# A change to a kernel

A Trainium2 kernel in Tile for eight cores. Each change is traced through the code before it is run; then its result is given, and at the end why.

## The inputs

From the reference program:

~~~python
kernel_name = 'mk_metaformer_d1_conv_nhwc256_f90abe'
~~~

The reference program's inputs, by name, type and shape, before any split over the cores:

~~~text
x: bfloat16 [4, 64, 64, 256]
L0_conv_kernel: bfloat16 [3, 3, 256, 256]
L0_conv_bias: bfloat16 [256]
L0_conv_offset_kernel: bfloat16 [3, 3, 256, 27]
L0_conv_offset_bias: bfloat16 [27]
L0_ffn_router_w: bfloat16 [8, 256]
L0_ffn_w1: bfloat16 [8, 256, 256]
L0_ffn_b1: bfloat16 [8, 256]
L0_ffn_w2: bfloat16 [8, 256, 256]
L0_ffn_b2: bfloat16 [8, 256]
~~~

## The kernel

This version passes the check below.

~~~python
import numpy as np
import concourse.bass as bass
from concourse import mybir
from concourse.libnrt import PhysicalAddress, get_dma_mask_from_physical, logical_to_physical_core_id
from concourse.masks import make_identity
F32 = mybir.dt.float32
BF16 = mybir.dt.bfloat16
FP16 = mybir.dt.float16
I32 = mybir.dt.int32
I16 = mybir.dt.int16
ALU = mybir.AluOpType
ACT = mybir.ActivationFunctionType
AX = mybir.AxisListType
NG = 16
NE = 8
Y_LIM = 4.5
X_LIM = 5.5
def input_shard_spec():
    return {"x": (("core_a", "core_b"), None, None, None)}
def _tables():
    p = np.arange(128)
    c4, r = (p % 64) % 4, p // 64
    k = np.arange(9)
    base = np.zeros((128, 2, 9), np.float32)
    base[:, 0, :] = (r - 0.5)[:, None] + (k // 3 - 1)[None, :]
    base[:, 1, :] = (c4 - 1.5)[:, None] + (k % 3 - 1)[None, :]
    wc = np.zeros((128, 2), np.float32)
    wc[:, 0] = (p % 40) // 4 - 4.5
    wc[:, 1] = 4 * (p // 40) + p % 4 - 5.5
    msk = np.ones((2, 128, 20), np.float32)
    msk[0, :, 0:2] = 0.0
    msk[1, :, 18:20] = 0.0
    org = np.zeros((2, 128, 2, 16), np.float32)
    for hh in range(2):
        org[hh, :, 0, :] = 32 * hh + 2 * np.arange(16)[None, :]
        org[hh, :, 1, :] = (4 * ((p % 64) // 4))[:, None]
    return base, wc, msk, org
def kernel(tc, ins, outs):
    nc = tc.nc
    V, S, T, G, SP = nc.vector, nc.scalar, nc.tensor, nc.gpsimd, nc.sync
    x, out = ins["x"], outs[0]
    pid = nc.partition_id()
    h = pid % 2
    base_np, wc_np, msk_np, org_np = _tables()
    base_d = nc.inline_tensor(base_np, name="t_base")
    wc_d = nc.inline_tensor(wc_np, name="t_wc")
    msk_d = nc.inline_tensor(msk_np, name="t_msk")
    org_d = nc.inline_tensor(org_np, name="t_org")
    from contextlib import ExitStack
    with ExitStack() as st:
        cp = st.enter_context(tc.tile_pool(name="const", bufs=1))
        sp = st.enter_context(tc.tile_pool(name="small", bufs=2))
        dp = st.enter_context(tc.tile_pool(name="dram", bufs=1, space=bass.MemoryType.DRAM))
        pp = st.enter_context(tc.tile_pool(name="psum", bufs=1, space=bass.MemoryType.PSUM))
        wp = st.enter_context(tc.tile_pool(name="work", bufs=2))
        xpad = dp.tile([18, 40, 4, 256], BF16, name="xpad")
        co = dp.tile([NG, 3, 128, 9], FP16, name="co")
        cbd = dp.tile([4, NE * 512], BF16, name="cbd")
        xfull = dp.tile([4096, 256], BF16, name="xfull")
        X = cp.tile([128, 20, 256], BF16, name="X")
        xf = x[0]
        def rows(r0, n):
            return xf[bass.ds(r0, n), :, :].rearrange("(i r) c d -> (r c) i d", r=2)
        SP.dma_start(out=X[:, 0:2, :], in_=rows(28 * h, 4))
        SP.dma_start(out=X[:, 2:6, :], in_=rows(32 * h, 8))
        SP.dma_start(out=X[:, 6:10, :], in_=rows(32 * h + 8, 8))
        SP.dma_start(out=X[:, 10:14, :], in_=rows(32 * h + 16, 8))
        SP.dma_start(out=X[:, 14:18, :], in_=rows(32 * h + 24, 8))
        SP.dma_start(out=X[:, 18:20, :], in_=rows(28 * h + 32, 4))
        msk = cp.tile([128, 20], F32, name="msk")
        S.dma_start(out=msk[:], in_=msk_d[bass.ds(h, 1), :, :].rearrange("o p i -> (o p) i"))
        Wof = cp.tile([128, 18, 27], BF16, name="Wof")
        S.dma_start(out=Wof[:], in_=ins["L0_conv_offset_kernel"].rearrange("a b (h p) f -> p (a b h) f", p=128))
        ob = cp.tile([1, 27], BF16, name="ob")
        S.dma_start(out=ob[:], in_=ins["L0_conv_offset_bias"].rearrange("(o f) -> o f", o=1))
        base = cp.tile([128, 2, 9], F32, name="base")
        S.dma_start(out=base[:], in_=base_d[:, :, :])
        wcs = cp.tile([128, 2], F32, name="wcs")
        S.dma_start(out=wcs[:], in_=wc_d[:, :])
        cb_ = cp.tile([128, 256], BF16, name="cb_")
        S.dma_start(out=cb_[:], in_=ins["L0_conv_bias"].rearrange("(o f) -> o f", o=1).broadcast_to([128, 256]))
        b1r = cp.tile([16, 128], BF16, name="b1r")
        S.dma_start(out=b1r[:], in_=ins["L0_ffn_b1"].rearrange("e (h p) -> (e h) p", p=128))
        b2 = cp.tile([8, 256], BF16, name="b2")
        S.dma_start(out=b2[:], in_=ins["L0_ffn_b2"][:, :])
        rwr = cp.tile([8, 256], BF16, name="rwr")
        S.dma_start(out=rwr[:], in_=ins["L0_ffn_router_w"][:, :])
        ident = cp.tile([128, 128], BF16, name="ident")
        make_identity(nc, ident[:])
        ones = cp.tile([1, 128], BF16, name="ones")
        V.memset(ones[:], 1.0)
        onec = cp.tile([128, 1], BF16, name="onec")
        V.memset(onec[:], 1.0)
        zer = cp.tile([40, 4 * 256], BF16, name="zer")
        V.memset(zer[:], 0.0)
        G.dma_start(out=xpad[0].rearrange("r c d -> r (c d)"), in_=zer[:])
        G.dma_start(out=xpad[17].rearrange("r c d -> r (c d)"), in_=zer[:])
        nwc = cp.tile([128, 2], F32, name="nwc")
        Wc = cp.tile([128, 18, 256], BF16, name="Wc")
        w1 = cp.tile([128, NE, 2, 256], BF16, name="w1")
        w2 = cp.tile([128, NE, 2, 256], BF16, name="w2")
        b1 = cp.tile([128, 16], F32, name="b1")
        rw = cp.tile([128, 2, 8], BF16, name="rw")
        mhalf = cp.tile([128, 8], F32, name="mhalf")
        V.memset(mhalf[:], -0.5)
        def rsqrt_pool(var, n, eps, y):
            ve = sp.tile([128, n], F32, name=f"ve{n}")
            G.tensor_scalar(ve[:], var, eps, None, ALU.add)
            G.tensor_tensor(y, ve[:], mhalf[:, 0:n], ALU.pow)
        def rsqrt(var, n, eps, y):
            ve = sp.tile([128, n], F32, name=f"rs_ve{n}")
            V.tensor_scalar(ve[:], var, eps, None, ALU.add)
            ii = sp.tile([128, n], I32, name=f"rs_i{n}")
            V.tensor_scalar(ii[:], ve[:].bitcast(I32), 1, None, ALU.logical_shift_right)
            V.tensor_scalar(y.bitcast(I32), ii[:], -1.0, float(0x5F3759DF), ALU.mult, ALU.add)
            t = sp.tile([128, n], F32, name=f"rs_t{n}")
            for _ in range(3):
                V.tensor_tensor(t[:], y, y, ALU.mult)
                V.scalar_tensor_tensor(t[:], t[:], -0.5, ve[:], ALU.mult, ALU.mult)
                V.scalar_tensor_tensor(y, t[:], 1.5, y, ALU.add, ALU.mult)
        def layer_norm_tiles(src, dst, n, eps, mask):
            mv = sp.tile([128, n, 2], F32, name=f"mv{n}")
            for i in range(n):
                bs = sp.tile([128, 6], F32, name="bs")
                V.bn_stats(bs[:], src[:, i, :])
                V.bn_aggr(mv[:, i, :], bs[:])
            rstd = sp.tile([128, n], F32, name=f"rstd{n}")
            rsqrt(mv[:, :, 1], n, eps, rstd[:])
            if mask is not None:
                V.tensor_tensor(rstd[:], rstd[:], mask, ALU.mult)
            for i in range(n):
                V.tensor_scalar(dst[:, i, :], src[:, i, :], mv[:, i, 0:1], rstd[:, i:i + 1], ALU.subtract, ALU.mult)
        p1 = tc.tile_pool(name="p1", bufs=1)
        p1s = p1.__enter__()
        xnT = p1s.tile([128, 3, 2, 36, 64], BF16, name="xnT")
        G.memset(xnT[:, 0, :, :, 0:1], 0.0)
        G.memset(xnT[:, 2, :, :, 63:64], 0.0)
        cot = cp.tile([128, NG, 3, 9], FP16, name="cot")
        far = cp.tile([128, 4, 2], F32, name="far")
        xns, pos = {}, {}
        TS = [(0, 5), (5, 10), (10, 15), (15, 20)]
        GS = [(0, 2), (2, 7), (7, 12), (12, 16)]
        mvs, rss, nms = {}, {}, {}
        def a_st(ch):
            t0, t1 = TS[ch]
            n = t1 - t0
            mv = mvs[ch] = sp.tile([128, n, 2], F32, name="mvA")
            bs = sp.tile([128, n, 6], F32, name="bsA")
            for i in range(n):
                V.bn_stats(bs[:, i, :], X[:, t0 + i, :])
            for i in range(n):
                V.bn_aggr(mv[:, i, :], bs[:, i, :])
            rs = rss[ch] = sp.tile([128, n], F32, name="rsA")
            rsqrt_pool(mv[:, :, 1], n, 1e-6, rs[:])
            G.tensor_tensor(rs[:], rs[:], msk[:, t0:t1], ALU.mult)
        def a_xn(ch):
            t0, t1 = TS[ch]
            n, mv, rs = t1 - t0, mvs[ch], rss[ch]
            xn = xns[ch] = p1s.tile([128, n, 256], BF16, name="xn", tag="xn", bufs=3)
            nv = n if ch == 0 else 3
            if nv < n:
                nm = sp.tile([128, n], F32, name="nmA")
                V.scalar_tensor_tensor(nm[:], mv[:, :, 0], -1.0, rs[:], ALU.mult, ALU.mult)
            for i in range(nv):
                V.tensor_scalar(xn[:, i, :], X[:, t0 + i, :], mv[:, i, 0:1], rs[:, i:i + 1], ALU.subtract, ALU.mult)
            for i in range(nv, n):
                S.activation(xn[:, i, :], X[:, t0 + i, :], ACT.Identity, bias=nm[:, i:i + 1], scale=rs[:, i:i + 1])
        def a_xs(ch):
            for i in range(*TS[ch]):
                SP.dma_start(out=xpad[1:17, 2 * i].rearrange("q c d -> q (c d)"), in_=xns[ch][0:64, i - TS[ch][0], :])
        def a_xw(ch):
            for i in range(*TS[ch]):
                G.dma_start(out=xpad[1:17, 2 * i + 1].rearrange("q c d -> q (c d)"), in_=xns[ch][64:128, i - TS[ch][0], :])
        def a_rows(ch):
            tiles = [i for i in range(*TS[ch]) if 1 <= i <= 18]
            return tiles, 2 * tiles[0] - 2, 2 * tiles[-1]
        def a_tp(ch):
            xn = xns[ch]
            tiles, ro, re = a_rows(ch)
            for hh in range(2):
                pt = pp.tile([128, len(tiles), 128], BF16, name="pt", tag="cv", bufs=2)
                for m, i in enumerate(tiles):
                    T.transpose(pt[:, m, :], xn[:, i - TS[ch][0], 128 * hh:128 * hh + 128], ident[:])
                S.copy(xnT[:, 1, hh, ro:re, :], pt[:].rearrange("p n (r c) -> p (n r) c", r=2))
        def a_sh(ch):
            _, ro, re = a_rows(ch)
            for hh in range(2):
                src = xnT[:, 1, hh, ro:re, :]
                V.tensor_copy(xnT[:, 0, hh, ro:re, 1:64], src[:, :, 0:63])
                V.tensor_copy(xnT[:, 2, hh, ro:re, 0:63], src[:, :, 1:64])
        def a_off(ch):
            g0, g1 = GS[ch]
            po = pos[ch] = pp.tile([128, g1 - g0, 27], F32, name="po", tag="ph2", bufs=2)
            for g in range(g0, g1):
                T.matmul(po[:, g - g0, :], lhsT=ones[:], rhs=ob[:], start=True, stop=False)
                n = 0
                for k in range(9):
                    for hh in range(2):
                        n += 1
                        r0 = 2 * g + k // 3 + 1
                        T.matmul(po[:, g - g0, :], lhsT=xnT[:, k % 3, hh, r0:r0 + 2, :], rhs=Wof[:, 2 * k + hh, :],
                                 start=False, stop=(n == 18))
        def a_co(ch):
            g0, g1 = GS[ch]
            m, po = g1 - g0, pos[ch]
            th = sp.tile([128, m, 9], F32, name=f"th{m}")
            S.activation(th[:], po[:, :, 18:27], ACT.Tanh, scale=0.5)
            V.tensor_tensor(cot[:, g0:g1, 0:2, :], po[:, :, 0:18].rearrange("p g (k a) -> p g a k", a=2),
                            base[:].rearrange("p (o a) k -> p o a k", o=1).broadcast_to([128, m, 2, 9]), ALU.add)
            V.tensor_scalar(cot[:, g0:g1, 2, :], th[:], 0.5, 0.5, ALU.mult, ALU.add)
            SP.dma_start(out=co[g0:g1].rearrange("g a p k -> p (g a) k"), in_=cot[:, g0:g1].rearrange("p g a k -> p (g a) k"))
            ab = sp.tile([128, m, 2, 9], FP16, name=f"ab{m}")
            V.tensor_scalar(ab[:].bitcast(I16), cot[:, g0:g1, 0:2, :].bitcast(I16), 0x7FFF, None, ALU.bitwise_and)
            V.tensor_reduce(far[:, ch, :], ab[:].rearrange("p g a k -> p a g k"), axis=AX.XY, op=ALU.max)
        Ss, wins, cobs = {}, {}, {}
        def fetch(g):
            cob = cobs[g] = wp.tile([128, 3, 1152], FP16, name="cob", bufs=5)
            SP.dma_start(out=cob[0:120].rearrange("p a t -> p (a t)"), in_=bass.AP(co.tensor, co[g].offset, [[0, 120], [1, 3456]]))
            win = wins[g] = wp.tile([120, 16, 256], BF16, name="win", bufs=4)
            for d in range(3):
                SP.dma_start(out=win[40 * d:40 * d + 40],
                             in_=xpad[d:d + 16, 2 * g:2 * g + 10].rearrange("q r c d -> (r c) q d"))
        def weights(g):
            cob = cobs[g][0:120]
            S.activation(cob[:, 1], cob[:, 1], ACT.Abs, bias=nwc[0:120, 1:2])
            V.tensor_scalar(cob[:, 0], cob[:, 0, :], wcs[0:120, 0:1], None, ALU.subtract)
            V.tensor_scalar(cob[:, 0].bitcast(I16), cob[:, 0].bitcast(I16), 0x7FFF, None, ALU.bitwise_and)
            V.tensor_scalar(cob[:, 1], cob[:, 1], 1.0, 1.0, ALU.min, ALU.subtract)
            V.tensor_scalar(cob[:, 0], cob[:, 0], 1.0, 1.0, ALU.min, ALU.subtract)
            G.tensor_tensor(cob[:, 0], cob[:, 0], cob[:, 2], ALU.mult)
        def weights2(g):
            cob = cobs[g][0:120]
            V.tensor_tensor(cob[:, 1], cob[:, 1], cob[:, 0], ALU.mult)
            Ss[g] = cob[:, 1].rearrange("p (r j c k) -> p r j c k", r=2, j=16, c=4)
        bils = {}
        def hats(g, fill=lambda: None):
            win, Sv = wins[g], Ss[g]
            bil = bils[g] = wp.tile([128, 2, 9, 128], BF16, name="bil", bufs=2)
            j0 = 0
            for nj in (6, 5, 5):
                for hh in range(2):
                    ph = pp.tile([128, 512], F32, name="ph", bufs=4)
                    ov = ph[:, 0:72 * nj].rearrange("p (k r j c) -> p r j c k", k=9, r=2, j=nj)
                    for jj in range(nj):
                        T.matmul(ov[:, :, jj], lhsT=win[:, j0 + jj, 128 * hh:128 * hh + 128],
                                 rhs=Sv[:, :, j0 + jj], start=True, stop=True)
                    bo = bil[:, hh].rearrange("p k (r q) -> p (k r) q", r=2)[:, :, 4 * j0:4 * (j0 + nj)]
                    src = ph[:, 0:72 * nj].rearrange("p (k q) -> p k q", q=4 * nj)
                    if hh == 1 and j0 < 11:
                        V.tensor_copy(bo, src)
                    else:
                        S.copy(bo, src)
                    if hh == 1 and j0 < 11:
                        fill()
                j0 += nj
        def far_samples():
            with tc.tile_pool(name="slow", bufs=1) as fp, tc.tile_pool(name="slow2", bufs=2) as f2:
                org = fp.tile([128, 2, 16], F32, name="org")
                SP.dma_start(out=org[:], in_=org_d[bass.ds(h, 1)].rearrange("o p a g -> (o p) a g"))
                with tc.For_i(0, 16, 1) as it:
                    xi = f2.tile([128, 2, 256], BF16, name="xi")
                    SP.dma_start(out=xi[:], in_=xf[bass.ds(it * 4, 4), :, :].rearrange("(i r) c d -> (r c) i d", r=2))
                    xo = f2.tile([128, 2, 256], BF16, name="xo")
                    layer_norm_tiles(xi, xo, 2, 1e-6, None)
                    SP.dma_start(out=xfull[bass.ds(it * 256, 256), :].rearrange("(i p) d -> p i d", p=128), in_=xo[:])
                shp = [128, 16, 9]
                ft = lambda nm: fp.tile(shp, F32, name=nm)
                W, inw, pos = [[None] * 2, [None] * 2], [[None] * 2, [None] * 2], [[None] * 2, [None] * 2]
                for a, (sh, lo, hi) in enumerate(((0.5, -4.0, 5.0), (1.5, -4.0, 7.0))):
                    u, f0, tmp = ft(f"u{a}"), ft(f"f{a}"), ft(f"tmp{a}")
                    V.tensor_scalar(u[:], cot[:, :, a, :], 100.0, -100.0, ALU.min, ALU.max)
                    V.tensor_scalar(u[:], u[:], sh, None, ALU.add)
                    V.tensor_scalar(f0[:], u[:], -0.5, None, ALU.add)
                    V.tensor_scalar(f0[:], f0[:], 12582912.0, None, ALU.add)
                    V.tensor_scalar(f0[:], f0[:], -12582912.0, None, ALU.add)
                    for c in range(2):
                        if c:
                            V.tensor_scalar(f0[:], f0[:], 1.0, None, ALU.add)
                        w, iw, ps = ft(f"w{a}{c}"), ft(f"iw{a}{c}"), ft(f"ps{a}{c}")
                        V.tensor_tensor(w[:], u[:], f0[:], ALU.subtract)
                        V.tensor_scalar(tmp[:], w[:], -1.0, None, ALU.mult)
                        V.tensor_tensor(w[:], w[:], tmp[:], ALU.max)
                        V.tensor_scalar(w[:], w[:], -1.0, 1.0, ALU.mult, ALU.add)
                        V.tensor_scalar(w[:], w[:], 0.0, None, ALU.max)
                        V.tensor_scalar(iw[:], f0[:], lo, None, ALU.is_ge)
                        V.tensor_scalar(tmp[:], f0[:], hi, None, ALU.is_le)
                        V.tensor_tensor(iw[:], iw[:], tmp[:], ALU.mult)
                        V.tensor_tensor(ps[:], f0[:], org[:, a, :].rearrange("p (g o) -> p g o", o=1).broadcast_to(shp), ALU.add)
                        V.tensor_scalar(tmp[:], ps[:], 0.0, None, ALU.is_ge)
                        V.tensor_tensor(w[:], w[:], tmp[:], ALU.mult)
                        V.tensor_scalar(tmp[:], ps[:], 63.0, None, ALU.is_le)
                        V.tensor_tensor(w[:], w[:], tmp[:], ALU.mult)
                        V.tensor_scalar(ps[:], ps[:], 0.0, 63.0, ALU.max, ALU.min)
                        W[a][c], inw[a][c], pos[a][c] = w, iw, ps
                wt = fp.tile([128, 16, 36], F32, name="wt")
                ix = fp.tile([128, 16, 36], I32, name="ix")
                tq = ft("tq")
                for cy in range(2):
                    for cx in range(2):
                        sl = slice(9 * (2 * cy + cx), 9 * (2 * cy + cx) + 9)
                        V.tensor_tensor(tq[:], inw[0][cy][:], inw[1][cx][:], ALU.mult)
                        V.tensor_scalar(tq[:], tq[:], -1.0, 1.0, ALU.mult, ALU.add)
                        V.tensor_tensor(tq[:], tq[:], W[0][cy][:], ALU.mult)
                        V.tensor_tensor(tq[:], tq[:], W[1][cx][:], ALU.mult)
                        V.tensor_tensor(wt[:, :, sl], tq[:], cot[:, :, 2, :], ALU.mult)
                        V.scalar_tensor_tensor(tq[:], pos[0][cy][:], 64.0, pos[1][cx][:], ALU.mult, ALU.add)
                        V.tensor_copy(ix[:, :, sl], tq[:])
                with tc.For_i(0, 16, 1) as it:
                    wg = f2.tile([128, 36], F32, name="wg")
                    V.tensor_copy(wg[:], wt[:, bass.ds(it, 1), :].rearrange("p o q -> p (o q)"))
                    ig = f2.tile([128, 36], I32, name="ig")
                    V.tensor_copy(ig[:], ix[:, bass.ds(it, 1), :].rearrange("p o q -> p (o q)"))
                    pc = pp.tile([128, 256], F32, name="pcs", tag="cv", bufs=2)
                    for k in range(9):
                        acc = None
                        for c in range(4):
                            q = 9 * c + k
                            gt = f2.tile([128, 256], BF16, name="gt")
                            G.indirect_dma_start(out=gt[:], out_offset=None, in_=xfull[:, :],
                                                 in_offset=bass.IndirectOffsetOnAxis(ap=ig[:, q:q + 1], axis=0))
                            na = f2.tile([128, 256], F32 if c < 3 else BF16, name="ac" if c < 3 else "acb")
                            if c == 0:
                                V.tensor_scalar(na[:], gt[:], wg[:, q:q + 1], None, ALU.mult)
                            else:
                                V.scalar_tensor_tensor(na[:], gt[:], wg[:, q:q + 1], acc[:], ALU.mult, ALU.add)
                            acc = na
                        ptf = pp.tile([128, 2, 128], BF16, name="ptf", tag="cv", bufs=2)
                        for hh in range(2):
                            T.transpose(ptf[:, hh, :], acc[:, 128 * hh:128 * hh + 128], ident[:])
                        sm = f2.tile([128, 2, 128], BF16, name="sm")
                        V.tensor_copy(sm[:], ptf[:])
                        for hh in range(2):
                            T.matmul(pc[:], lhsT=sm[:, hh, :], rhs=Wc[:, 2 * k + hh, :],
                                     start=(k == 0 and hh == 0), stop=(k == 8 and hh == 1))
                    xg = X[:, bass.ds(it + 2, 1), :].rearrange("p o d -> p (o d)")
                    V.tensor_tensor(xg, xg, pc[:], ALU.add)
        ms = st.enter_context(tc.manual_schedule())
        for k in range(3):
            SP.dma_start(out=Wc[:, 6 * k:6 * k + 6, :], in_=ins["L0_conv_kernel"][k].rearrange("b (h p) f -> p (b h) f", p=128))
        a_st(0)
        a_st(1)
        a_xn(0)
        a_xs(0)
        a_xw(0)
        a_tp(0)
        a_st(2)
        a_xn(1)
        a_xs(1)
        a_xw(1)
        a_tp(1)
        a_sh(0)
        a_off(0)
        a_st(3)
        a_xn(2)
        a_tp(2)
        a_co(0)
        fetch(0)
        fetch(1)
        a_xs(2)
        a_xw(2)
        a_sh(1)
        a_off(1)
        G.tensor_scalar(nwc[:], wcs[:], -1.0, None, ALU.mult)
        a_xn(3)
        a_xs(3)
        a_xw(3)
        a_tp(3)
        a_sh(2)
        a_off(2)
        a_sh(3)
        a_off(3)
        a_co(1)
        fetch(2)
        weights(0)
        a_co(2)
        weights2(0)
        a_co(3)
        fm = sp.tile([128, 2], F32, name="fm")
        V.tensor_reduce(fm[:], far[:].rearrange("p c a -> p a c"), axis=AX.X, op=ALU.max)
        fy = sp.tile([128, 1], F32, name="fy")
        V.tensor_scalar(fy[:], fm[:, 0:1], X_LIM - Y_LIM, None, ALU.add)
        fb = sp.tile([128, 1], BF16, name="fb")
        V.tensor_tensor(fy[:], fy[:], fm[:, 1:2], ALU.max)
        V.tensor_scalar(fb[:], fy[:], X_LIM, None, ALU.is_gt)
        pf = pp.tile([1, 256], F32, name="pf", tag="cv", bufs=2)
        T.matmul(pf[:, 0:1], lhsT=onec[:], rhs=fb[:], start=True, stop=True)
        fi = sp.tile([1, 1], I32, name="fi")
        V.tensor_copy(fi[:], pf[:, 0:1])
        pt = pp.tile([128, 3, 16], BF16, name="ptb", tag="cv", bufs=2)
        T.transpose(pt[:, 0, 0:16], b1r[:], ident[0:16, 0:16])
        T.transpose(pt[:, 1, 0:8], rwr[:, 0:128], ident[0:8, 0:8])
        T.transpose(pt[:, 2, 0:8], rwr[:, 128:256], ident[0:8, 0:8])
        V.tensor_copy(b1[:], pt[:, 0, :])
        V.tensor_copy(rw[:], pt[:, 1:3, 0:8])
        weights(1)
        hats(0)
        fetch(3)
        weights2(1)
        weights(2)
        p1.__exit__(None, None, None)
        flag = nc.values_load(fi[0:1, 0:1], min_val=0, max_val=128)
        with tc.If(flag > 0):
            far_samples()
        mp = st.enter_context(tc.tile_pool(name="moe", bufs=2))
        O = [cp.tile([128, 4, 256], BF16, name=f"O{b}") for b in range(4)]
        EV = dp.tile([NG * 8, 128, 256], BF16, name="EV")
        state, toks = {}, {}
        def conv(g):
            b = g // 4
            if g % 4 == 0:
                state[b] = dict(
                    tokT=mp.tile([128, 2, 512], BF16, name="tokT", bufs=3),
                    lg=sp.tile([128, 4, 8], F32, name="lg"),
                    basef=mp.tile([128, 4, 256], F32, name="basef", bufs=3))
            bil = bils[g]
            pc = pp.tile([128, 256], F32, name="pc", tag="cv", bufs=2)
            for k in range(9):
                for hh in range(2):
                    T.matmul(pc[:], lhsT=bil[:, hh, k, :], rhs=Wc[:, 2 * k + hh, :], start=(k == 0 and hh == 0), stop=(k == 8 and hh == 1))
            return pc
        xbs = {}
        def residual(g):
            xbs[g] = wp.tile([128, 256], F32, name="xb", bufs=3)
            G.tensor_tensor(xbs[g][:], X[:, g + 2, :], cb_[:], ALU.add)
        def ln2(g, pc):
            t = wp.tile([128, 256], F32, name="t", bufs=3)
            V.tensor_tensor(t[:], pc[:], xbs[g][:], ALU.add)
            bs = sp.tile([128, 6], F32, name="bs2")
            mv = sp.tile([128, 2], F32, name="mv2")
            V.bn_stats(bs[:], t[:])
            V.bn_aggr(mv[:], bs[:])
            rstd = sp.tile([128, 1], F32, name="rstdB", bufs=3)
            nm = sp.tile([128, 1], F32, name="nm2", bufs=3)
            nmm = sp.tile([128, 1], F32, name="nmm2")
            G.tensor_scalar(nmm[:], mv[:, 0:1], -1.0, None, ALU.mult)
            rsqrt_pool(mv[:, 1:2], 1, 1e-5, rstd[:])
            G.tensor_tensor(nm[:], nmm[:], rstd[:], ALU.mult)
            lns[g] = t, nm, rstd
        lns = {}
        def ln2b(g):
            t, nm, rstd = lns[g]
            tok = toks[g] = wp.tile([128, 256], BF16, name="tok")
            S.activation(tok[:], t[:], ACT.Identity, bias=nm[:], scale=rstd[:])
            G.tensor_tensor(state[g // 4]["basef"][:, g % 4, :], t[:], tok[:], ALU.add)
        def tr(g):
            s, gb, tok = state[g // 4], g % 4, toks[g]
            pt = pp.tile([128, 2, 128], BF16, name="pt2", tag="cv", bufs=2)
            for hh in range(2):
                T.transpose(pt[:, hh, :], tok[:, 128 * hh:128 * hh + 128], ident[:])
            S.copy(s["tokT"][:, :, 128 * gb:128 * gb + 128], pt[:])
        def logits(g):
            s, gb = state[g // 4], g % 4
            pl = pp.tile([128, 8], F32, name="pl", tag="cv", bufs=2)
            for hh in range(2):
                T.matmul(pl[:], lhsT=s["tokT"][:, hh, 128 * gb:128 * gb + 128], rhs=rw[:, hh, :], start=(hh == 0), stop=(hh == 1))
            V.tensor_copy(s["lg"][:, gb, :], pl[:])
        def router(b):
            s = state[b]
            lg = s["lg"]
            bc = lambda ap: ap.broadcast_to([128, 4, 8])
            m8 = sp.tile([128, 4, 8], F32, name="m8")
            for i in range(4):
                V.max(m8[:, i, :], lg[:, i, :])
            d = sp.tile([128, 4, 8], F32, name="d")
            V.tensor_tensor(d[:], lg[:], bc(m8[:, :, 0:1]), ALU.subtract)
            mk = sp.tile([128, 4, 8], F32, name="mk")
            V.tensor_tensor(mk[:], lg[:], bc(m8[:, :, 1:2]), ALU.is_ge)
            th = sp.tile([128, 4, 8], F32, name="th2")
            S.activation(th[:], d[:], ACT.Tanh, scale=0.5)
            den = sp.tile([128, 4, 8], F32, name="den")
            V.tensor_scalar(den[:], th[:], -1.0, 1.0, ALU.mult, ALU.add)
            V.reciprocal(den[:], den[:])
            V.scalar_tensor_tensor(d[:], th[:], 1.0, den[:], ALU.add, ALU.mult)
            em = sp.tile([128, 4, 8], F32, name="em")
            V.tensor_tensor(em[:], d[:], mk[:], ALU.mult)
            z = sp.tile([128, 4, 1], F32, name="z")
            V.tensor_reduce(z[:, :, 0], d[:], axis=AX.X, op=ALU.add)
            z2 = sp.tile([128, 4, 1], F32, name="z2")
            V.tensor_reduce(z2[:, :, 0], em[:], axis=AX.X, op=ALU.add)
            V.scalar_tensor_tensor(z[:], z[:], 1e-12, z2[:], ALU.mult, ALU.max)
            V.reciprocal(z[:], z[:])
            s["comb"] = sp.tile([128, 4, 8], BF16, name="comb")
            V.tensor_tensor(s["comb"][:], em[:], bc(z[:]), ALU.mult)
        def router2(b):
            s = state[b]
            pt = pp.tile([8, 4, 128], BF16, name="pt3", tag="cv", bufs=2)
            for i in range(4):
                T.transpose(pt[:, i, :], s["comb"][:, i, :], ident[:])
            combT = sp.tile([8, 512], BF16, name="combT")
            V.tensor_copy(combT[:], pt[:].rearrange("p a b -> p (a b)"))
            SP.dma_start(out=cbd[b].rearrange("(e t) -> e t", e=8), in_=combT[:])
            CB = mp.tile([128, NE, 512], BF16, name="CB", bufs=2)
            SP.dma_start(out=CB[:].rearrange("p e t -> p (e t)"), in_=bass.AP(cbd.tensor, cbd[b].offset, [[0, 128], [1, NE * 512]]))
            s["CB"], s["combT"] = CB, combT
        def moe(b):
            s = state[b]
            HS = []
            for e in range(NE):
                hs = mp.tile([128, 2, 512], BF16, name=f"HS{e}", bufs=1)
                HS.append(hs)
                for hh in range(2):
                    ph2 = pp.tile([128, 512], F32, name="ph2", bufs=2)
                    for dd in range(2):
                        T.matmul(ph2[:], lhsT=w1[:, e, dd, 128 * hh:128 * hh + 128], rhs=s["tokT"][:, dd, :], start=(dd == 0), stop=(dd == 1))
                    hg = wp.tile([128, 512], BF16, name="hg", bufs=3)
                    S.activation(hg[:], ph2[:], ACT.Gelu, bias=b1[:, 2 * e + hh:2 * e + hh + 1])
                    V.tensor_tensor(hs[:, hh, :], hg[:], s["CB"][:, e, :], ALU.mult)
                    yield
            for i in range(4):
                py = pp.tile([128, 256], F32, name="py", tag="ph2", bufs=2)
                T.matmul(py[:], lhsT=s["combT"][:, 128 * i:128 * i + 128], rhs=b2[:], start=True, stop=False)
                for e in range(NE):
                    for hh in range(2):
                        T.matmul(py[:], lhsT=HS[e][:, hh, 128 * i:128 * i + 128], rhs=w2[:, e, hh, :], start=False, stop=(e == 7 and hh == 1))
                V.tensor_tensor(O[b][:, i, :], py[:], s["basef"][:, i, :], ALU.add)
                yield
        of = out.rearrange("a b c d -> (a b c d)").rearrange("(g p d) -> g p d", p=128, d=256)
        r0 = pid == 0
        pieces = [(0, 0, 4), (1, 0, 4), (2, 0, 4), (3, 0, 2), (3, 2, 3), (3, 3, 4)]
        with tc.collective(replica_groups=[list(range(8))], shared_outs=[EV[:]], sems=len(pieces)) as cc:
            def send(n):
                b, i0, i1 = pieces[n]
                SP.dma_start(out=of[4 * b + i0:4 * b + i1].rearrange("g p d -> p g d"), in_=O[b][:, i0:i1, :], cond=r0)
                for arm in tc.SwitchCoreId([mybir.EngineType.Pool], n=128):
                    rank = arm.logical % 8
                    if rank == 0:
                        if n == 0:
                            cc.wait_entry_barrier(synchronizes=[EV[:]])
                        cc.wait_inc(cc.sems[n], 3 * 16 + 4 * 8, acquire=[EV[:]])
                        continue
                    dst = logical_to_physical_core_id(arm.logical - rank, arm.node_id_4)
                    pa = PhysicalAddress.from_phys(dst, node_id=arm.node_id_4)
                    g = 16 * rank + 4 * b
                    cc.remote_dma(EV[g + i0:g + i1].rearrange("g p d -> p g d"), O[b][:, i0:i1, :],
                                  remote_sem=cc.sems[n], pid=pa.pnc, routing_id=pa.rid,
                                  dma_engine_mask=get_dma_mask_from_physical(int(arm) % 128, dst))
            def collect(n):
                b, i0, i1 = pieces[n]
                sl = lambda t: t.rearrange("(r g) p d -> r g p d", r=8)[1:8, 4 * b + i0:4 * b + i1].rearrange("r g p d -> r (g p d)")
                SP.dma_start(out=sl(of), in_=sl(EV[:]), cond=r0)
            gens = []
            def fill():
                while gens:
                    try:
                        next(gens[0])
                        return
                    except StopIteration:
                        gens.pop(0)
            sends = {0: 10, 1: 14}
            collects = {0: 12, 1: 16}
            residual(0)
            for g in range(NG + 1):
                if g + 4 < NG:
                    fetch(g + 4)
                if g == 1:
                    SP.dma_start(out=w1[:].rearrange("p e h f -> p (e h) f"), in_=ins["L0_ffn_w1"].rearrange("e (h p) f -> p (e h) f", p=128))
                if g == 3:
                    SP.dma_start(out=w2[:].rearrange("p e h f -> p (e h) f"), in_=ins["L0_ffn_w2"].rearrange("e (h p) f -> p (e h) f", p=128))
                if g + 2 < NG:
                    weights2(g + 2)
                if g in (6, 10, 14):
                    gens.append(moe((g - 6) // 4))
                if g + 1 < NG:
                    hats(g + 1, fill)
                if 1 <= g:
                    ln2b(g - 1)
                if g + 3 < NG:
                    weights(g + 3)
                if g + 1 < NG:
                    residual(g + 1)
                if g < NG:
                    pc = conv(g)
                fill()
                if g >= 1:
                    tr(g - 1)
                if g < NG:
                    ln2(g, pc)
                fill()
                if g % 4 == 1 and g > 1:
                    router2(g // 4 - 1)
                if g >= 1:
                    logits(g - 1)
                if g >= 1 and g % 4 == 0:
                    router(g // 4 - 1)
                fill()
                for n in sends:
                    if sends[n] == g:
                        send(n)
                for n in collects:
                    if collects[n] == g:
                        collect(n)
                fill()
            for _ in range(3):
                fill()
            router2(3)
            while gens:
                fill()
            gens.append(moe(3))
            fill()
            send(2)
            for _ in range(17):
                fill()
            collect(2)
            send(3)
            fill()
            send(4)
            collect(3)
            fill()
            send(5)
            collect(4)
            collect(5)
~~~

## The check

Each version is built for the chip and then run in the instruction-level simulator with its race detector on. The run must end, and the outputs must be finite and agree with the reference within bounds. A version can fail by a data race, a semaphore race, a deadlock, NaN or inf, wrong values, a read of memory that it has not written, or a refusal by the build. The simulator fills memory that was never written with NaN and refuses most reads of bytes that still belong to an earlier tile. Tile gives a tile its slot at its first write; tiles of one tag take their slots in the order in which the code first writes them, while other ready work may be reordered; a deadlock over slots is found when the kernel is built. The race detector takes semaphore waits and drains, with what follows from them, as order. Queue order serves between TensorE's matmuls and transposes, except in the row-tile case below; on another engine it does not order a compute instruction's write after an earlier compute instruction's read, whatever the distance. It also counts as data races, when nothing orders them, two engines on one PSUM bank and 32-partition quadrant, reads included; two matmuls from different row tiles of one tiling mode into one bank and quadrant; and two Pool instructions in which different Q7 cores both read or both write the same 16 partitions, the cores being counted from each operand's start partition. A wait on an engine's compute instruction covers its earlier compute instructions. Most reads of SBUF or PSUM bytes last written under another tensor's name are refused, padding included.

## Change 1, to the kernel above

~~~diff
--- before.py
+++ after.py
@@ -156,7 +156,7 @@
         def a_xn(ch):
             t0, t1 = TS[ch]
             n, mv, rs = t1 - t0, mvs[ch], rss[ch]
-            xn = xns[ch] = p1s.tile([128, n, 256], BF16, name="xn", tag="xn", bufs=3)
+            xn = xns[ch] = p1s.tile([128, n, 256], BF16, name="xn", tag="xn", bufs=4)
             nv = n if ch == 0 else 3
             if nv < n:
                 nm = sp.tile([128, n], F32, name="nmA")
@@ -220,14 +220,14 @@
             for d in range(3):
                 SP.dma_start(out=win[40 * d:40 * d + 40],
                              in_=xpad[d:d + 16, 2 * g:2 * g + 10].rearrange("q r c d -> (r c) q d"))
-        def weights(g):
+        def weights(g, M=G):
             cob = cobs[g][0:120]
             S.activation(cob[:, 1], cob[:, 1], ACT.Abs, bias=nwc[0:120, 1:2])
             V.tensor_scalar(cob[:, 0], cob[:, 0, :], wcs[0:120, 0:1], None, ALU.subtract)
             V.tensor_scalar(cob[:, 0].bitcast(I16), cob[:, 0].bitcast(I16), 0x7FFF, None, ALU.bitwise_and)
             V.tensor_scalar(cob[:, 1], cob[:, 1], 1.0, 1.0, ALU.min, ALU.subtract)
             V.tensor_scalar(cob[:, 0], cob[:, 0], 1.0, 1.0, ALU.min, ALU.subtract)
-            G.tensor_tensor(cob[:, 0], cob[:, 0], cob[:, 2], ALU.mult)
+            M.tensor_tensor(cob[:, 0], cob[:, 0], cob[:, 2], ALU.mult)
         def weights2(g):
             cob = cobs[g][0:120]
             V.tensor_tensor(cob[:, 1], cob[:, 1], cob[:, 0], ALU.mult)
@@ -310,7 +310,7 @@
                     V.tensor_copy(wg[:], wt[:, bass.ds(it, 1), :].rearrange("p o q -> p (o q)"))
                     ig = f2.tile([128, 36], I32, name="ig")
                     V.tensor_copy(ig[:], ix[:, bass.ds(it, 1), :].rearrange("p o q -> p (o q)"))
-                    pc = pp.tile([128, 256], F32, name="pcs", tag="cv", bufs=2)
+                    pc = pp.tile([128, 256], F32, name="pcs", tag="ph2", bufs=2)
                     for k in range(9):
                         acc = None
                         for c in range(4):
@@ -324,7 +324,7 @@
                             else:
                                 V.scalar_tensor_tensor(na[:], gt[:], wg[:, q:q + 1], acc[:], ALU.mult, ALU.add)
                             acc = na
-                        ptf = pp.tile([128, 2, 128], BF16, name="ptf", tag="cv", bufs=2)
+                        ptf = pp.tile([128, 2, 128], BF16, name="ptf", tag="ph", bufs=4)
                         for hh in range(2):
                             T.transpose(ptf[:, hh, :], acc[:, 128 * hh:128 * hh + 128], ident[:])
                         sm = f2.tile([128, 2, 128], BF16, name="sm")
@@ -356,13 +356,11 @@
         a_co(0)
         fetch(0)
         fetch(1)
-        a_xs(2)
         a_xw(2)
         a_sh(1)
         a_off(1)
         G.tensor_scalar(nwc[:], wcs[:], -1.0, None, ALU.mult)
         a_xn(3)
-        a_xs(3)
         a_xw(3)
         a_tp(3)
         a_sh(2)
@@ -371,9 +369,10 @@
         a_off(3)
         a_co(1)
         fetch(2)
-        weights(0)
+        weights(0, V)
+        weights2(0)
         a_co(2)
-        weights2(0)
+        weights(1, V)
         a_co(3)
         fm = sp.tile([128, 2], F32, name="fm")
         V.tensor_reduce(fm[:], far[:].rearrange("p c a -> p a c"), axis=AX.X, op=ALU.max)
@@ -392,11 +391,21 @@
         T.transpose(pt[:, 2, 0:8], rwr[:, 128:256], ident[0:8, 0:8])
         V.tensor_copy(b1[:], pt[:, 0, :])
         V.tensor_copy(rw[:], pt[:, 1:3, 0:8])
-        weights(1)
+        state, toks = {}, {}
+        def conv(g, part):
+            if part == 0:
+                pcs[g] = pp.tile([128, 256], F32, name="pc", tag="cv", bufs=2)
+            for n in (range(10) if part == 0 else range(10, 18)):
+                T.matmul(pcs[g][:], lhsT=bils[g][:, n % 2, n // 2, :], rhs=Wc[:, n, :], start=(n == 0), stop=(n == 17))
+        pcs = {}
+        weights2(1)
         hats(0)
+        conv(0, 0)
+        conv(0, 1)
+        weights(2)
         fetch(3)
-        weights2(1)
-        weights(2)
+        a_xs(2)
+        a_xs(3)
         p1.__exit__(None, None, None)
         flag = nc.values_load(fi[0:1, 0:1], min_val=0, max_val=128)
         with tc.If(flag > 0):
@@ -404,25 +413,17 @@
         mp = st.enter_context(tc.tile_pool(name="moe", bufs=2))
         O = [cp.tile([128, 4, 256], BF16, name=f"O{b}") for b in range(4)]
         EV = dp.tile([NG * 8, 128, 256], BF16, name="EV")
-        state, toks = {}, {}
-        def conv(g):
-            b = g // 4
-            if g % 4 == 0:
-                state[b] = dict(
-                    tokT=mp.tile([128, 2, 512], BF16, name="tokT", bufs=3),
-                    lg=sp.tile([128, 4, 8], F32, name="lg"),
-                    basef=mp.tile([128, 4, 256], F32, name="basef", bufs=3))
-            bil = bils[g]
-            pc = pp.tile([128, 256], F32, name="pc", tag="cv", bufs=2)
-            for k in range(9):
-                for hh in range(2):
-                    T.matmul(pc[:], lhsT=bil[:, hh, k, :], rhs=Wc[:, 2 * k + hh, :], start=(k == 0 and hh == 0), stop=(k == 8 and hh == 1))
-            return pc
+        def begin(b):
+            state[b] = dict(
+                tokT=mp.tile([128, 2, 512], BF16, name="tokT", bufs=3),
+                lg=sp.tile([128, 4, 8], F32, name="lg"),
+                basef=mp.tile([128, 4, 256], F32, name="basef", bufs=3))
         xbs = {}
         def residual(g):
             xbs[g] = wp.tile([128, 256], F32, name="xb", bufs=3)
             G.tensor_tensor(xbs[g][:], X[:, g + 2, :], cb_[:], ALU.add)
-        def ln2(g, pc):
+        def ln2(g):
+            pc = pcs[g]
             t = wp.tile([128, 256], F32, name="t", bufs=3)
             V.tensor_tensor(t[:], pc[:], xbs[g][:], ALU.add)
             bs = sp.tile([128, 6], F32, name="bs2")
@@ -548,7 +549,6 @@
                         gens.pop(0)
             sends = {0: 10, 1: 14}
             collects = {0: 12, 1: 16}
-            residual(0)
             for g in range(NG + 1):
                 if g + 4 < NG:
                     fetch(g + 4)
@@ -556,30 +556,34 @@
                     SP.dma_start(out=w1[:].rearrange("p e h f -> p (e h) f"), in_=ins["L0_ffn_w1"].rearrange("e (h p) f -> p (e h) f", p=128))
                 if g == 3:
                     SP.dma_start(out=w2[:].rearrange("p e h f -> p (e h) f"), in_=ins["L0_ffn_w2"].rearrange("e (h p) f -> p (e h) f", p=128))
+                if g % 4 == 0 and g < NG:
+                    begin(g // 4)
                 if g + 2 < NG:
                     weights2(g + 2)
                 if g in (6, 10, 14):
                     gens.append(moe((g - 6) // 4))
                 if g + 1 < NG:
                     hats(g + 1, fill)
+                if g + 3 < NG:
+                    weights(g + 3)
                 if 1 <= g:
                     ln2b(g - 1)
-                if g + 3 < NG:
-                    weights(g + 3)
-                if g + 1 < NG:
-                    residual(g + 1)
                 if g < NG:
-                    pc = conv(g)
+                    residual(g)
+                if 0 < g < NG:
+                    conv(g, 0)
+                if g >= 1:
+                    tr(g - 1)
+                if 0 < g < NG:
+                    conv(g, 1)
+                if g < NG:
+                    ln2(g)
                 fill()
                 if g >= 1:
-                    tr(g - 1)
-                if g < NG:
-                    ln2(g, pc)
+                    logits(g - 1)
                 fill()
                 if g % 4 == 1 and g > 1:
                     router2(g // 4 - 1)
-                if g >= 1:
-                    logits(g - 1)
                 if g >= 1 and g % 4 == 0:
                     router(g // 4 - 1)
                 fill()
~~~

### Trace

1. Hunks in order.
 - `xn` goes from `bufs=3` to `bufs=4` in pool p1.
 - `weights(g, M=G)` makes the engine of its last multiply a parameter.
 - In `far_samples`, `pcs` moves from tag cv to ph2 and `ptf` from cv to ph.
 - `a_xs(2)` and `a_xs(3)` move from their early places to after `fetch(3)`.
 - `weights(0, V)`, `weights2(0)` and `weights(1, V)` are reordered around `a_co(2)`.
 - `conv` is split in two parts with a dict `pcs`. `conv(0)` now runs before the `If`, and `state` moves up.
 - `begin(b)` holds the per-block tiles, and `ln2` takes its accumulator from `pcs`.
 - The loop body is reordered: `weights`, `ln2b`, `residual(g)`, half a conv, `tr`, the other half, `ln2`, `logits`, `router2`.

2. Space for `xn`. One slot is 5·256·2 = 2560 bytes per partition. `xnT` is 3·2·36·64·2 = 27648, so p1 holds 27648 + 4·2560 = 37888. p1 closes before moe opens. moe holds tokT 6144, basef 12288, CB 16384 and HS 16384, which is 51200, with the same pools beneath it. The p1 peak stays below a peak that already fits, so this closes.

3. Late stores into `xpad`. Does a fetch read a row before `a_xs(2)` or `a_xs(3)` writes it? `fetch(g)` reads `xpad[d:d+16, 2 * g:2 * g + 10]`, that is tiles g to g+4. Tiles 0–4 are ch 0, 5–9 ch 1, 10–14 ch 2, 15–19 ch 3. `fetch(0)` needs 0–4, `fetch(1)` 1–5, `fetch(2)` 2–6 and `fetch(3)` 3–7, all in ch 0 and 1, whose `a_xs` calls stay early. `fetch(5)` at loop g=1 needs 5–9. The first to need ch 2 is `fetch(6)` at g=2 (tiles 6–10), and the first to need ch 3 is `fetch(11)` at g=7. Both follow the stores in the code, so each is a tracked read after write on the DRAM tile. The odd rows still come from `a_xw`, unmoved. No unwritten row is read.

4. Lifetime of `xn` for those stores. With four slots and four chunks no `xn` slot is reused, so xns[2] and xns[3] are intact when SP reads them. The DMAs of both calls are issued before `p1.__exit__`, so they count among the accesses that the slow or moe pool's reuse of those bytes must wait for. This is the same kind of release as for `xnT`, which TensorE reads. Closed.

5. `weights(0, V)` and `weights(1, V)`. The operands are FP16 SBUF tiles starting at partition 0, and multiply is legal on VectorE. `cob` of 0 and 1 comes from `fetch(0)` and `fetch(1)`, which read co[0] and co[1], written by `a_co(0)` (groups 0–1). `nwc` is written by Pool before either call. `weights2(0)` follows at once on the same engine. The Trainium skill warns that the DRAIN after each VectorE op does not make a same-engine read after write safe, so a wait or an explicit drain is required. Here both go through tracked tiles, and Tile emits the waits. `weights2(1)` comes once, before `hats(0)`; `hats(1)` at g=0 uses Ss[1]. `weights(2)` precedes `weights2(2)` at g=0. At a middle trip g=6, `weights2(8)` follows `weights(8)` of g=5, and `weights(9)` uses the cob fetched at g=5. No index is skipped or doubled.

6. `conv(0)` before the `If`. `pcs = {}` is assigned before the first call, so the closure finds it. Part 0 covers n=0..9 and part 1 n=10..17. `bils[g][:, n % 2, n // 2, :]` with `Wc[:, n, :]` equals the old pair hh, k with 2k+hh. Start at n=0 and stop at n=17 are right. Wc is loaded before the phase, and bil(0) comes from `hats(0)` just above.

7. PSUM slots over the `If`. cv 2, ph2 2 and ph 4 make 8 banks. pc(0) holds one cv slot until `ln2(0)` after the `If`. Would `far_samples` starve on cv? It no longer uses cv: `pcs` takes ph2 and `ptf` takes ph. The ph2 tiles alive before are the four `po`, all read by `a_co(3)` or earlier. The six ph tiles of `hats(0)` are all evacuated by `V.tensor_copy` or `S.copy` in `hats(0)`. `ptf` is 512 bytes and `pcs` 1 KiB, each within one bank. Nine `ptf` per trip over four slots is not a multiple; `sm`, with nine per trip over two slots in the same loop, has the same shape of count, and each `ptf` is consumed by its copy within the trip. No tile is held across the back edge. Closed.

8. Does the branch disturb results? `far_samples` adds into X, and `residual(0)` reads `X[:, g + 2, :]` after the `If`, at g=0. pc(0) is computed before the `If`, so it does not depend on that add. The far term is still counted once.

9. cv slots in the loop. Tiles of a trip are pc(g), pt2(g-1), pl(g-1), and pt3 when g%4=1 and g>1. At g=0 only pc(0) is live, and `ln2(0)` reads it. At g=1, pc(1) and pt2(0) take the two slots. pl(0) needs one back: pt2 is freed by `S.copy` in `tr(0)`, and pc(1) by the add in `ln2(1)`, both written before `logits(0)`. At g=5, pt3 needs a slot back from pc(5), pt2(4) or pl(4), all read by instructions written before `router2(0)`. At g=6, pc(6) needs a slot of pl(4) or pt3, both read by VectorE copies in trip 5. At g=16 only pt2(15) and pl(15) appear. No slot waits on a later instruction of its own queue.

10. Transpose in mid-accumulation. `tr(g-1)` runs between `conv(g, 0)` and `conv(g, 1)`. Could it clear the group's bits? The Trainium skill's PSUM page says a 2-byte transpose clears the bits of its bank as `first_mm` does, but only that bank. pt2 occupies the other cv slot, because pc(g) is still live, and two live tiles take separate padded banks. The partial sum survives. The ScalarE copy of pt2 also stays in the other bank, so no collision arises.

11. Other rings. bil has two slots: `hats(g+1)` at trip g overwrites bil(g-1), whose reader `conv(g-1)` is in trip g-1, or before the loop for 0. win has four: `fetch(g+4)` overwrites win(g), read by `hats(g)` a trip earlier. xb, t, nm2 and rstdB have three slots, with use spanning at most one trip; tok has two, with writer and reader in one trip. `begin(b)` runs at g=4b, before `ln2b(4b)` and `tr(4b)` at g=4b+1, and `ln2b(4b-1)` still uses state[b-1].

12. Engine cycles in a trip. Pool runs the weights multiply, the basef add, the residual, then the `ln2` pieces. ScalarE runs Abs, tok, then the pt2 copy. Each waits only on earlier work: tok(g-1) on `ln2(g-1)`, the pt2 copy on transposes placed after `conv(g, 0)`. Pool operands all start at partition 0, so the core assignment agrees.

13. Fill counts. A full trip still has two fills in `hats` and four others, six in all. Trips 6–9 give 24, covering the 20 steps of `moe(0)` before `send(0)` at g=10. Trips 10–13 do the same for `moe(1)` and `send(1)` at 14. `router2(0)` at g=5 precedes `moe(0)` at g=6. `logits(4b+3)` still precedes `router(b)` in trip 4b+4. The collective part and its counts are untouched.

14. Weighing. No step ended in a fault. The riskiest new access is pc(0) held in cv across the `If`, closed by moving `pcs` and `ptf` to tags ph2 and ph; next is the late `a_xs(2)`, closed by `fetch(6)` being its first reader. The forecast is a pass, with small doubt left for a live PSUM tile crossing the conditional block and its loops.

Verdict before the run: it passes the check (chance of passing: 89 in 100).

### Result

The version passed the check.

## Why change 1 passed

A near version deadlocked:

~~~text
concourse.bass_interp.DeadlockException: Deadlock detected!
Tile ptf_1073 (needed by I-865, BassTileConditionalBlock from kernel.py::411) is waiting for a slot of tag 'cv' of pool 'psum' (bufs=2); only 1 of that tag's slots is held (by pc_809), but this control-flow block can't start until as many are free as its body uses.
If the tiles on a line above must be live at the same time, raise bufs= for their tag or give some of them another tag.
Core 0, ins I-1331, BassTilePoolBoundary (alloc boundary of pool moe) from kernel.py::413 deadlocked waiting for instruction I-1329, BassTilePoolBoundary (release boundary of pool slow2) from kernel.py::257 to complete in instruction I-1331
[cut]
~~~

From that version to this one:

~~~diff
--- before.py
+++ after.py
@@ -311,5 +311,5 @@
                     ig = f2.tile([128, 36], I32, name="ig")
                     V.tensor_copy(ig[:], ix[:, bass.ds(it, 1), :].rearrange("p o q -> p (o q)"))
-                    pc = pp.tile([128, 256], F32, name="pcs", tag="cv", bufs=2)
+                    pc = pp.tile([128, 256], F32, name="pcs", tag="ph2", bufs=2)
                     for k in range(9):
                         acc = None
@@ -325,5 +325,5 @@
                                 V.scalar_tensor_tensor(na[:], gt[:], wg[:, q:q + 1], acc[:], ALU.mult, ALU.add)
                             acc = na
-                        ptf = pp.tile([128, 2, 128], BF16, name="ptf", tag="cv", bufs=2)
+                        ptf = pp.tile([128, 2, 128], BF16, name="ptf", tag="ph", bufs=4)
                         for hh in range(2):
                             T.transpose(ptf[:, hh, :], acc[:, 128 * hh:128 * hh + 128], ident[:])
~~~

The riskiest place is `conv(0, 0)` and `conv(0, 1)` standing before `with tc.If(flag > 0):`. They write `pcs[0]`, a `cv` tile, which stays live until `ln2(0)` reads it after the block. `cv` has two slots, so one is left while the conditional block starts.

The rule comes from the message: a control-flow block cannot start until as many slots of a tag are free as its body uses. In the near version `far_samples` took both `cv` slots, for `pcs` and for `ptf`. The message says `ptf_1073` waits for tag `cv`, with only one slot held, by `pc_809`. The holder is released only by `ln2(0)`, behind the block, so the block never starts. The alloc boundary of pool moe then waits for the release boundary of `slow2`.

The only lines that differ put `pcs` on `tag="ph2"` and `ptf` on `tag="ph"`. The `po` tiles are last read in `a_co`, and the `ph` tiles of `hats(0)` are copied out inside `hats(0)`. Both calls precede the block, so these tags can be entirely free when it starts, and the body uses no `cv` slot. In the kernel before the change, `conv(0)` ran after the `If`, so no accumulator was held across it.

On a chip. No chip run of this version is shown, and a pass in the simulator leaves that open.

The trace in hindsight. The forecast was right. Step 7 decided it: pc(0) holds one `cv` slot across the `If`, and `far_samples` draws on `ph2` and `ph` instead. It did not state the block-entry rule, but its check that earlier `ph2` and `ph` tiles are consumed before the block is what that rule needs.

Step 9 holds: pl(0) needs one of the two `cv` slots back, and both releases, the `S.copy` in `tr(0)` and the add in `ln2(1)`, are written before `logits(0)`.

Recounted: p1 37888 bytes, moe 51200, six fills per trip, 24 over trips 6–9 against 20 steps. The pass settles the doubt in step 14 about a PSUM tile crossing the block.

To carry over. When a change makes a PSUM tile live across a Tile conditional block, count for each tag the slots the block's body uses against those still held at entry by tiles released only after it.
